# Reordering the last attention pass: a dedicated step list for the final batch and earlier preparation of the last two shared-expert weight chunks

A Trainium2 kernel in raw Bass, reviewed for correctness before it was run.

## The reference

~~~python
import numpy as np
import jax
import jax.numpy as jnp
def _softmax(x, axis=-1):
    return jax.nn.softmax(x, axis=axis)
def _gelu(x):
    return jax.nn.gelu(x, approximate=True)
def _silu(x):
    return jax.nn.silu(x)
def _sigmoid(x):
    return jax.nn.sigmoid(x)
def _layernorm(x, axis=-1, eps=1e-05):
    m = jnp.mean(x, axis=axis, keepdims=True)
    v = jnp.var(x, axis=axis, keepdims=True)
    return (x - m) / jnp.sqrt(v + eps)
def _scatter_add(tgt, idx, src, axis=0):
    return tgt.at[idx].add(src)
def _segment_sum(src, seg, n):
    return jax.ops.segment_sum(src, seg, n)
kernel_name = 'mk_seq_preln_d1_jaxref_r4_d73c2d'
def setup_inputs(seed: int=0):
    np.random.seed(seed)
    _w = jnp.asarray
    def _L0_attn_setup():
        import jax, jax.numpy as jnp
        import numpy as np
        D_MODEL = 256
        NUM_HEADS = 16
        B, S = (1, 1024)
        key = jax.random.key(seed)
        kx, kq, kk, kv, ko = jax.random.split(key, 5)
        std = (1.0 / D_MODEL) ** 0.5
        def trunc(k):
            return std * jax.random.truncated_normal(k, -3.0, 3.0, (D_MODEL, D_MODEL), dtype=jnp.float32)
        return {'x': jax.random.normal(kx, (B, S, D_MODEL), dtype=jnp.float32), 'W_Q': trunc(kq), 'W_K': trunc(kk), 'W_V': trunc(kv), 'W_O': trunc(ko)}
    _L0_attn_in = _L0_attn_setup()
    def _L0_ffn_setup():
        import jax, jax.numpy as jnp
        import numpy as np
        HIDDEN = 256
        MOE_FF = 128
        SHARED_FF = 704
        NUM_EXPERTS = 16
        TOP_K = 2
        NORM_TOPK = True
        key = jax.random.key(seed)
        ks = jax.random.split(key, 8)
        s = 0.02
        return {'layer_input': jax.random.normal(ks[0], (1, 512, HIDDEN), dtype=jnp.float32), 'gate_w': jax.random.normal(ks[1], (NUM_EXPERTS, HIDDEN), dtype=jnp.float32) * s, 'w_gate_up': jax.random.normal(ks[2], (NUM_EXPERTS, HIDDEN, 2 * MOE_FF), dtype=jnp.float32) * s, 'w_down': jax.random.normal(ks[3], (NUM_EXPERTS, MOE_FF, HIDDEN), dtype=jnp.float32) * s, 'shared_w_gate': jax.random.normal(ks[4], (SHARED_FF, HIDDEN), dtype=jnp.float32) * s, 'shared_w_up': jax.random.normal(ks[5], (SHARED_FF, HIDDEN), dtype=jnp.float32) * s, 'shared_w_down': jax.random.normal(ks[6], (HIDDEN, SHARED_FF), dtype=jnp.float32) * s, 'shared_gate_w': jax.random.normal(ks[7], (1, HIDDEN), dtype=jnp.float32) * s}
    _L0_ffn_in = _L0_ffn_setup()
    _d = {'L0_attn_x': _L0_attn_in['x'], 'L0_attn_W_Q': _L0_attn_in['W_Q'], 'L0_attn_W_K': _L0_attn_in['W_K'], 'L0_attn_W_V': _L0_attn_in['W_V'], 'L0_attn_W_O': _L0_attn_in['W_O'], 'L0_ffn_gate_w': _L0_ffn_in['gate_w'], 'L0_ffn_w_gate_up': _L0_ffn_in['w_gate_up'], 'L0_ffn_w_down': _L0_ffn_in['w_down'], 'L0_ffn_shared_w_gate': _L0_ffn_in['shared_w_gate'], 'L0_ffn_shared_w_up': _L0_ffn_in['shared_w_up'], 'L0_ffn_shared_w_down': _L0_ffn_in['shared_w_down'], 'L0_ffn_shared_gate_w': _L0_ffn_in['shared_gate_w']}
    _x0 = _d['L0_attn_x']
    _d['L0_attn_x'] = jax.random.normal(jax.random.fold_in(jax.random.key(seed), 1), (8, 512, 256), dtype=_x0.dtype)
    del _x0
    return _d
def reference(L0_attn_x, L0_attn_W_Q, L0_attn_W_K, L0_attn_W_V, L0_attn_W_O, L0_ffn_gate_w, L0_ffn_w_gate_up, L0_ffn_w_down, L0_ffn_shared_w_gate, L0_ffn_shared_w_up, L0_ffn_shared_w_down, L0_ffn_shared_gate_w):
    def _L0_attn_ref(x, W_Q, W_K, W_V, W_O):
        import jax, jax.numpy as jnp
        import numpy as np
        D_MODEL = 256
        NUM_HEADS = 16
        B, S = (1, 1024)
        Bx, Sx, Dm = x.shape
        H = NUM_HEADS
        d_attn = Dm // H
        Q = x @ W_Q.T
        K = x @ W_K.T
        V = x @ W_V.T
        Q = Q.reshape(Bx, Sx, H, d_attn).transpose(0, 2, 1, 3)
        K = K.reshape(Bx, Sx, H, d_attn).transpose(0, 2, 1, 3)
        V = V.reshape(Bx, Sx, H, d_attn).transpose(0, 2, 1, 3)
        scale = 1.0 / jnp.sqrt(jnp.asarray(d_attn, dtype=x.dtype))
        attn = jnp.einsum('bhqd,bhkd->bhqk', Q, K) * scale
        causal = jnp.tril(jnp.ones((Sx, Sx), dtype=bool))
        attn = jnp.where(causal, attn, jnp.asarray(-jnp.inf, dtype=attn.dtype))
        probs = jax.nn.softmax(attn, axis=-1)
        y = jnp.einsum('bhqk,bhkd->bhqd', probs, V)
        y = y.transpose(0, 2, 1, 3).reshape(Bx, Sx, Dm)
        return y @ W_O.T
    def _L0_ffn_ref(layer_input, gate_w, w_gate_up, w_down, shared_w_gate, shared_w_up, shared_w_down, shared_gate_w):
        import jax, jax.numpy as jnp
        import numpy as np
        HIDDEN = 256
        MOE_FF = 128
        SHARED_FF = 704
        NUM_EXPERTS = 16
        TOP_K = 2
        NORM_TOPK = True
        B, S, D = layer_input.shape
        x = layer_input.reshape(-1, D)
        N = x.shape[0]
        shared = jax.nn.silu(x @ shared_w_gate.T) * (x @ shared_w_up.T) @ shared_w_down.T
        shared = shared * jax.nn.sigmoid(x @ shared_gate_w.T)
        logits = x @ gate_w.T
        probs = jax.nn.softmax(logits.astype(jnp.float32), axis=-1)
        rw, sel = jax.lax.top_k(probs, TOP_K)
        if NORM_TOPK:
            rw = rw / rw.sum(axis=-1, keepdims=True)
        rw = rw.astype(x.dtype)
        combine = jnp.zeros((N, NUM_EXPERTS), x.dtype).at[jnp.arange(N)[:, None], sel].set(rw)
        gu = jnp.einsum('nd,edf->nef', x, w_gate_up)
        g, h = jnp.split(gu, 2, axis=-1)
        h = jax.nn.silu(g) * h
        expert_out = jnp.einsum('nef,efd,ne->nd', h, w_down, combine)
        out = expert_out + shared
        return out.reshape(B, S, D)
    x = L0_attn_x
    x = x + _L0_attn_ref(_layernorm(x, axis=-1), L0_attn_W_Q, L0_attn_W_K, L0_attn_W_V, L0_attn_W_O)
    x = x + _L0_ffn_ref(_layernorm(x, axis=-1), L0_ffn_gate_w, L0_ffn_w_gate_up, L0_ffn_w_down, L0_ffn_shared_w_gate, L0_ffn_shared_w_up, L0_ffn_shared_w_down, L0_ffn_shared_gate_w)
    return x
_drawn_inputs = setup_inputs
def setup_inputs(seed=0):
    import zlib
    import numpy as np
    out = dict(_drawn_inputs(seed))
    spreads = {}
    factors = {'L0_ffn_gate_w': 7.261,
     'L0_ffn_w_gate_up': 6.734,
     'L0_ffn_w_down': 6.73,
     'L0_ffn_shared_w_gate': 4.117,
     'L0_ffn_shared_w_up': 4.06,
     'L0_ffn_shared_w_down': 4.078,
     'L0_ffn_shared_gate_w': 8.0}
    for name, (base, spread) in spreads.items():
        noise = np.random.default_rng([zlib.crc32(name.encode()), seed]).standard_normal(out[name].shape)
        drawn = base * np.exp(spread * noise) if base else spread * noise
        out[name] = jnp.asarray(drawn.astype(out[name].dtype))
    for name, factor in factors.items():
        out[name] = (out[name] * factor).astype(out[name].dtype)
    return out
~~~

## The kernel before

This version passed the check below.

Parts that the change does not touch are left out, as marked.

~~~python
import concourse.bass as bass
from concourse import mybir
from contextlib import ExitStack
P = 128
B, S, D = 8, 512, 256
H, DH = 16, 16
DK = D // P
TB = S // P
NT = B * TB
HU = 8
GH = 4
UNITS = H // HU
GROUPS = HU // GH
STRIP = P // GH
E = 16
LOGITS = E + 1
EPS = 1e-5
NEG = -1.0e30
SCALE = float(DH) ** -0.5
HALVES = 2
SLOTS_U = HU // HALVES
PARTS = 4
ROWS = P // HALVES
PART_M = 3
BANK = 512
PAIRS = 5
PAIR = 2 * BANK
def block_of(head, kt):
    slot, half = divmod(head, HALVES)
    width = (TB - kt) * P
    if kt == 0:
        return slot, half * BANK, width
    if kt == 1:
        return 2 + slot, half * BANK, width
    if kt == 3:
        return 2 + slot, half * BANK + 3 * P, width
    return 4, half * BANK + slot * 2 * P, width
MAX_JOBS = []
for g in range(GROUPS):
    MAX_JOBS += [(qt, (2 * g + s,)) for qt in (3, 2) for s in range(2)] + [(1, (2 * g, 2 * g + 1))]
MAX_JOBS += [(0, (0, 1, 2, 3))]
MAX_SPLIT = [[0, 1, 2, 3, 4, 5], [5, 6, 7, 8, 9, 11]]
BANKS = 8
def phase_steps(it, u, with_max, with_scores, between):
    steps = []
    scored = (it - 1, 1) if u == 0 else (it, 0)
    for g in range(GROUPS):
        for p in range(PAIRS):
            if with_scores:
                steps.append(("S", (*scored, g, p)))
            if with_max:
                steps += [("max", (it, u, n, half)) for n in range(MAX_SPLIT[g][p], MAX_SPLIT[g][p + 1]) for half in range(HALVES)]
            steps += between.get((g, p), [])
    return steps
def steps_of_batch(it):
    before, this, after = it >= 1, it < B, it + 1 < B
    def only(condition, *steps):
        return list(steps) if condition else []
    old, new = it - 1, it + 1
    steps = only(before, ("PV", (old, 1)))
    steps += phase_steps(it, 0, this, before, {(0, 1): only(before, ("oT", (old, 1))),
                                               (0, 3): only(after, ("xT", (new, 0)), ("xT", (new, 1))),
                                               (1, 0): only(after, ("Q", (new, 0))),
                                               (1, 1): only(after, ("K", (new, 0))),
                                               (1, 3): only(before, ("PV", (old, 2)))})
    steps += only(before, ("PV", (old, 3))) + only(this, ("mT", (it, 0)))
    steps += only(after, ("Q", (new, 1))) + only(before, ("oT", (old, 2)), ("oT", (old, 3))) + only(after, ("K", (new, 1)))
    steps += phase_steps(it, 1, this, this, {(0, 1): only(before, ("oTT", (old, 0)), ("oTT", (old, 1))),
                                             (0, 3): only(before, ("O", (old, 0)), ("O", (old, 1)), ("moments_x1", old)),
                                             (1, 0): only(after, ("V", (new, 0))) + only(it == B - 1, ("W", 0)),
                                             (1, 1): only(after, ("V", (new, 1))),
                                             (1, 2): only(it + 2 < B, ("moments_x", it + 2)) + only(it == B - 1, ("W", 1)),
                                             (1, 3): only(this, ("PV", (it, 0)))})
    steps += only(it == B - 1, ("W", 2), ("W", 3)) + only(it >= 2, ("R", old - 1))
    steps += only(before, ("x2T", (old, 0)), ("x2T", (old, 1))) + only(this, ("oT", (it, 0)), ("mT", (it, 1)))
    steps += only(before, ("L", (old, 0)), ("L", (old, 1)))
    steps += only(it == B, ("W", 4), ("W", 5), ("R", old))
    return steps
START_STEPS = [("moments_x", 0)] + [(kind, (0, k)) for kind, k in
                                    (("xT", 0), ("xT", 1), ("Q", 0), ("K", 0), ("Q", 1), ("K", 1), ("V", 0), ("V", 1))] + [("moments_x", 1)]
EMPTIED_BY = {"xT": "dve", "Q": "dve", "K": "dve", "max": "dve", "mT": "act", "V": "act", "oT": "dve", "oTT": "dve",
              "O": "dve", "x2T": "act", "L": "dve"}
BANKS_OF = {"S": HALVES, "PV": 1}
SPLIT_STEPS = ("xT", "Q", "K", "oTT")
class Schedule:
    def __init__(self):
        self.batches = [START_STEPS] + [steps_of_batch(it) for it in range(B + 1)]
        self.steps = [step for part in self.batches for step in part]
        self.place = {step: n for n, step in enumerate(self.steps)}
        assert len(self.place) == len(self.steps)
        self.banked = [(*step, n) for step in self.steps for n in range(BANKS_OF.get(step[0], step[0] in EMPTIED_BY))]
        self.banked_place = {step: n for n, step in enumerate(self.banked)}
        self.totals = {"ready": self.sums(lambda kind: kind in EMPTIED_BY), "hi": self.sums(lambda kind: kind in SPLIT_STEPS)}
        for engine in ("act", "dve"):
            self.totals[engine] = self.sums(lambda kind: EMPTIED_BY.get(kind) == engine)
    def sums(self, counts):
        out = [0]
        for kind, _ in self.steps:
            out.append(out[-1] + bool(counts(kind)))
        return out
    def before(self, what, kind, which):
        return self.totals[what][self.place[kind, which]]
    def upto(self, what, kind, which):
        return self.totals[what][self.place[kind, which] + 1]
    def bank(self, kind, which, n=0):
        return self.banked_place[kind, which, n] % BANKS
    def freed(self, kind, which, n=0):
        if kind == "S":
            b, u, g, p = which
            return "exp", HALVES * (PAIRS * (GROUPS * (UNITS * b + u) + g) + p) + n + 1
        if kind == "PV":
            return "copy", UNITS * GROUPS * which[0] + which[1] + 1
        return EMPTIED_BY[kind], self.upto(EMPTIED_BY[kind], kind, which)
    def bank_before(self, kind, which, n=0):
        place = self.banked_place[kind, which, n] - BANKS
        return self.freed(*self.banked[place]) if place >= 0 else None
def is_number(value, *which):
    return isinstance(value, int) and value in which
class Chain:
    def __init__(self, engine, sem):
        self.engine, self.sem, self.n = engine, sem, 0
    def step(self, instruction):
        instruction.then_inc(self.sem, 1)
        self.n += 1
    def wait(self):
        self.engine.wait_ge(self.sem, self.n)
class Ticks(Chain):
    def __init__(self, engine, sem, tiny):
        super().__init__(engine, sem)
        self.tiny = tiny
    def tick(self):
        if self.n:
            self.wait()
        self.step(self.tiny())
def exact_product(pe, out, stationary, moving, start, stop):
    (s_hi, s_lo), (m_hi, m_lo) = stationary, moving
    pe.matmul(out, s_hi, m_hi, start=start, stop=False)
    pe.matmul(out, s_hi, m_lo, start=False, stop=False)
    return pe.matmul(out, s_lo, m_hi, start=False, stop=stop)
def build_attention(nc, ctx, ident, stacks, projected, w_lo, x, wq, wk, wv, wo, gates, shared_up, shared_down, logits_all, top, index,
                    qk_dram, x1_dram, xn2_dram, xg_dram):
    f32, f32r, bf16 = mybir.dt.float32, mybir.dt.float32r, mybir.dt.bfloat16
    ALU, ACT, AX = mybir.AluOpType, mybir.ActivationFunctionType, mybir.AxisListType
    def sb(name, shape, dt):
        return ctx.enter_context(nc.sbuf_tensor(name, shape, dt))
    def ps(name, shape):
        return ctx.enter_context(nc.psum_tensor(name, shape, f32))
    def sem(name):
        return ctx.enter_context(nc.semaphore(name))
    w_hi = sb("w_hi", [P, 4, DK, D], f32r)
    gates_sb = sb("gates_sb", [P, DK, LOGITS], f32)
    ident16 = sb("ident16", [P, P], bf16)
    mask16 = sb("mask16", [P, P], bf16)
    minus_half = sb("minus_half", [P, TB], f32)
    zeros = sb("zeros", [P, D], f32)
    xb = sb("xb", [P, TB, D], f32)
    xn = sb("xn", [P, TB, D], f32)
    xT_hi = sb("xT_hi", [P, DK, S], f32r)
    xT_lo = sb("xT_lo", [P, DK, S], f32r)
    even = stacks[:, :].rearrange("p (n s t) -> p n s t", n=2 * UNITS, s=SLOTS_U)
    qk = projected[:, :].rearrange("p (u op part t) -> p u op part t", u=UNITS, op=2, part=2)
    qk_sb = [qk[:, u] for u in range(UNITS)]
    q_st = [[even[:, 2 * u], sb(f"q_st{u}", [P, SLOTS_U, S], f32r)] for u in range(UNITS)]
    k_st = [[even[:, 2 * u + 1], sb(f"k_st{u}", [P, SLOTS_U, S], f32r)] for u in range(UNITS)]
    up_parts, down_parts, stage, xn_f, _ = ffn_views(stacks, projected, w_lo)
    chunks = []
    for src, (hi, lo) in ((shared_up, up_parts), (shared_down, down_parts)):
        width = FF if src is shared_up else EW
        for first in range(0, src.shape[1], width):
            cols = slice(first, first + width)
            chunks.append((src[:, cols], hi[:, cols], lo[:, cols]))
    assert len(chunks) == 6
    v_aug = [sb(f"v_aug{n}", [P, TB, H, STRIP], f32) for n in range(2)]
    probs = sb("probs", [P, GROUPS, PAIRS * PAIR], f32)
    wstage = probs[:, 0, 0:4 * DK * D].rearrange("p (n k d) -> p n k d", n=4, k=DK)
    const_rows = probs[0:P // PARTS, 1, 0:2 * SLOTS_U * S].rearrange("p (op n) -> p op n", op=2)
# ... lines 177 to 183 left out
    xn2 = sb("xn2", [P, TB, D], f32)
    x2T = sb("x2T", [P, DK, S], f32)
    stats = [sb(f"stats{n}", [P, TB, 6], f32) for n in range(2)]
    mean_var = [sb(f"mean_var{n}", [P, TB, 2], f32) for n in range(2)]
    rstd = [sb(f"rstd{n}", [P, TB], f32) for n in range(2)]
    pool_scratch, dve_scratch = sb("pool_scratch", [1, 1], f32), sb("dve_scratch", [1, 1], f32)
    ps_w = ps("ps_w", [P, BANKS, BANK])
    weights_in, gates_in = [sem(f"weights_in{n}") for n in range(4)], sem("gates_in")
    w_hi_made, w_lo_made = sem("w_hi_made"), sem("w_lo_made")
    zeros_made, rows_made, const_rows_out = sem("zeros_made"), sem("rows_made"), sem("const_rows_out")
    zero_rows_out = sem("zero_rows_out")
    x_in, xres_in = sem("x_in"), sem("xres_in")
    moments_done = [sem(f"moments_done{n}") for n in range(2)]
    rstd_done, xn_done, xn2_done = sem("rstd_done"), sem("xn_done"), sem("xn2_done")
    work_ready = sem("work_ready")
    freed = {"act": sem("freed_by_act"), "dve": sem("freed_by_dve")}
    hi_done = sem("hi_done")
    stack_out = sem("stack_out")
    stack_in = [sem(f"stack_in{u}") for u in range(UNITS)]
    max_row_in = [sem(f"max_row_in{u}") for u in range(UNITS)]
    scores_ready, exp_done, mask_done = sem("scores_ready"), sem("exp_done"), sem("mask_done")
    pv_done, o_copied = sem("pv_done"), sem("o_copied")
    emptied = {**freed, "exp": exp_done, "copy": o_copied}
    x1_out, xn2_out = sem("x1_out"), sem("xn2_out")
    shared_in, shared_hi, shared_lo = [sem("shared_in0"), sem("shared_in1")], sem("shared_hi"), sem("shared_lo")
    first_in = sem("first_in")
    dve_chain, pool_chain, dve_ticks, pool_ticks = (sem(n) for n in ("dve_chain", "pool_chain", "dve_ticks", "pool_ticks"))
    x_v = x.rearrange("b (t p) d -> b p t d", p=P)
    x1_v = x1_dram.rearrange("(b t p) d -> b p t d", b=B, p=P)
    xn2_v = xn2_dram.rearrange("(b t p) d -> b p t d", b=B, p=P)
    plan = Schedule()
    Q_PARTS, K_PARTS = (0, 0, 1), (0, 1, 0)
    WRITES_U, READS_U = 6, 2
    POOL_CONSTS = 9
    ZERO_DMAS = MOE_TILES // 4
    def stacks_ready(b):
        return 16 * READS_U * (b + 1)
    def rows_ready(b):
        return 16 * HALVES * (b + 1)
    def weight_view(tile, n, u):
        cols = tile[:, u * P:(u + 1) * P]
        return cols.rearrange("p (h d s) -> p h d s", h=HALVES, d=DH) if n < 2 else cols
    def weight_source(n, k, u):
        cols = wstage[:, n, k, u * P:(u + 1) * P]
        return cols.rearrange("p (s h d) -> p h d s", h=HALVES, d=DH) if n < 2 else cols
    block = ctx.enter_context(nc.Block())
    @block.sync
    def _(sp):
        def stack_out_of_sbuf(b, u):
            sp.wait_ge(freed["dve"], plan.freed("K", (b, u))[1])
            if b:
                sp.wait_ge(stack_in[u], stacks_ready(b - 1))
            for op, parts in enumerate((Q_PARTS, K_PARTS)):
                rows = qk_dram[u, op].rearrange("(hd n) s t -> hd s n t", n=PARTS)
                for n, part in enumerate(parts):
                    sp.dma_start(rows[:, :, n, :], qk_sb[u][:, op, part].bitcast(f32)).then_inc(stack_out, 16)
        def stack_back(b, u):
            sp.wait_ge(stack_out, 16 * WRITES_U * (UNITS * b + u + 1))
            if b == 0 and u == 0:
                sp.wait_ge(const_rows_out, 32 * UNITS)
            if b >= 2:
                sp.wait_ge(scores_ready, GROUPS * PAIRS * (UNITS * (b - 2) + u + 1))
            for op, dst in enumerate((q_st[u][b % 2], k_st[u][b % 2])):
                sp.dma_start(dst[:, :, :].bitcast(f32), qk_dram[u, op]).then_inc(stack_in[u], 16)
        def max_rows(b, u):
            sp.wait_ge(freed["act"], plan.freed("mT", (b, u))[1])
            for half in range(HALVES):
                row = half * ROWS + PART_M
                sp.dma_start(q_st[u][b % 2][row:row + 1].bitcast(f32).rearrange("o s t -> o (s t)"),
                             max_row[u][half * SLOTS_U:(half + 1) * SLOTS_U, :].bitcast(f32)).then_inc(max_row_in[u], 16)
        def zero_rows(n):
            if n == 0:
                sp.wait_ge(zeros_made, 1)
            sp.dma_start(xg_dram[n * 4:(n + 1) * 4].rearrange("t p d -> p t d"), zeros[:, :].unsqueeze(1).to_broadcast([P, 4, D])).then_inc(zero_rows_out, 16)
        def shared_weights(n):
            src, hi, _ = chunks[n]
            if n == 0:
                sp.wait_ge(scores_ready, GROUPS * PAIRS * UNITS * (B - 1))
                sp.wait_ge(stack_out, 16 * WRITES_U * UNITS * B)
            if n >= 2:
                sp.wait_ge(shared_lo, n - 1)
            sp.dma_start(stage[:, n % 2, 0:src.shape[1]], src).then_inc(shared_in[n % 2], 16)
        def body(it):
            before, this, after = it >= 1, it < B, it + 1 < B
            if it + 2 < B:
                sp.wait_ge(xn_done, it + 2)
                sp.dma_start(xb[:, :, :], x_v[it + 2]).then_inc(x_in, 16)
            if before:
                if it >= 2:
                    sp.wait_ge(x1_out, 16 * (it - 1))
                    sp.wait_ge(xn2_done, it - 1)
                sp.dma_start(x1[:, :, :], x_v[it - 1]).then_inc(xres_in, 16)
            if after:
                stack_out_of_sbuf(it + 1, 0)
            if this:
                max_rows(it, 0)
            if it == B - 1:
                shared_weights(0)
                shared_weights(1)
                sp.wait_ge(xn2_out, 16)
                sp.dma_start(xn_f, xn2_v[0]).then_inc(first_in, 16)
            if after:
                stack_back(it + 1, 0)
                stack_out_of_sbuf(it + 1, 1)
                stack_back(it + 1, 1)
            if before:
                sp.wait_ge(freed["dve"], plan.freed("O", (it - 1, 1))[1])
                sp.dma_start(x1_v[it - 1], x1[:, :, :]).then_inc(x1_out, 16)
            for n in range(it * 3, min(it * 3 + 3, ZERO_DMAS)):
                zero_rows(n)
            if it == B - 1:
                shared_weights(2)
                shared_weights(3)
            if this:
                max_rows(it, 1)
            if it == B:
                shared_weights(4)
                shared_weights(5)
            if before:
                sp.wait_ge(xn2_done, it)
                sp.dma_start(xn2_v[it - 1], xn2[:, :, :]).then_inc(xn2_out, 16)
        sp.dma_start(xb[:, :, :], x_v[0]).then_inc(x_in, 16)
        for n, w in enumerate((wq, wk, wv, wo)):
            sp.dma_start(wstage[:, n], w).then_inc(weights_in[n], 16)
        sp.dma_start(gates_sb[:, :, :], gates).then_inc(gates_in, 16)
        sp.wait_ge(rows_made, 2)
        for u in range(UNITS):
            for op in range(2):
                sp.dma_start(qk_dram[u, op].rearrange("(hd n) s t -> n hd (s t)", n=PARTS)[PART_M], const_rows[:, op]).then_inc(const_rows_out, 16)
        sp.wait_ge(xn_done, 1)
        sp.dma_start(xb[:, :, :], x_v[1]).then_inc(x_in, 16)
        for u in range(UNITS):
            stack_out_of_sbuf(0, u)
            stack_back(0, u)
        for it in range(B + 1):
            body(it)
        sp.wait_ge(x1_out, 16 * B)
        sp.wait_ge(xn2_out, 16 * B)
        sp.wait_ge(zero_rows_out, 16 * ZERO_DMAS)
        sp.wait_ge(first_in, 16)
    @block.gpsimd
    def _(pool):
        chain = Chain(pool, pool_chain)
        ticks = Ticks(pool, pool_ticks, lambda: pool.tensor_tensor(out=pool_scratch[:, 0:1], in0=minus_half[0:1, 0:1],
                                                                   in1=minus_half[0:1, 0:1], op=ALU.add))
        def layer_norm(n, source, target, apply=True):
            mv = mean_var[n]
            chain.step(pool.tensor_scalar(out=rstd[n][:, :], in0=mv[:, :, 1], scalar1=EPS, scalar2=None, op0=ALU.add))
            chain.wait()
            power = pool.tensor_tensor(out=rstd[n][:, :], in0=rstd[n][:, :], in1=minus_half[:, :], op=ALU.pow)
            if not apply:
                power.then_inc(rstd_done, 1)
                return
            chain.step(power)
            chain.wait()
            ticks.tick()
            for t in range(TB):
                out = pool.tensor_scalar(out=target[:, t, :], in0=source[:, t, :], scalar1=mv[:, t, 0:1],
                                         scalar2=rstd[n][:, t:t + 1], op0=ALU.subtract, op1=ALU.mult)
            return out
        def masks(b, group):
            G, g = b * UNITS * GROUPS + group, group % GROUPS
            for p in range(PAIRS):
                pool.wait_ge(exp_done, HALVES * (PAIRS * G + p + 1))
                ticks.tick()
                v = probs[:, g, p * PAIR:(p + 1) * PAIR]
                for first_col, step, number in [[(0, BANK, 2)], [(0, BANK, 2), (3 * P, BANK, 2)], [(0, 2 * P, 4)]][(p >= 2) + (p >= 4)]:
                    diagonal = v.rearrange("p (k n) -> p k n", n=step)[:, :, first_col:first_col + P]
                    masked = pool.affine_select(out=diagonal, in_=diagonal, compare_op=ALU.is_ge, fill=0.0, base=0,
                                                pattern=[[0, number], [1, P]], channel_multiplier=-1)
                masked.then_inc(mask_done, 1)
        def norm_x(b):
            pool.wait_ge(moments_done[0], b + 1)
            ticks.tick()
            pool.wait_ge(work_ready, plan.upto("ready", "xT", (b - 1, 1)))
            layer_norm(0, xb, xn).then_inc(xn_done, 1)
        def norm_x1(b):
            pool.wait_ge(moments_done[1], b + 1)
            if b:
                pool.wait_ge(xn2_out, 16 * b)
                pool.wait_ge(work_ready, plan.upto("ready", "x2T", (b - 1, 1)))
            ticks.tick()
            if b < B - 1:
                layer_norm(1, x1, xn2).then_inc(xn2_done, 1)
            else:
                layer_norm(1, x1, xn2, apply=False)
        chain.step(pool.memset(minus_half[:, :], -0.5))
        chain.step(pool.memset(ident[:, :], 0.0))
        chain.step(pool.memset(ident16[:, :], 0.0))
        chain.step(pool.memset(mask16[:, :], 0.0))
        chain.wait()
        for m in (ident, ident16):
            chain.step(pool.affine_select(out=m[:, :], in_=m[:, :], compare_op=ALU.not_equal, fill=1.0, base=0,
                                          pattern=[[-1, P]], channel_multiplier=1))
        chain.step(pool.affine_select(out=mask16[:, :], in_=mask16[:, :], compare_op=ALU.is_ge, fill=NEG, base=0,
                                      pattern=[[-1, P]], channel_multiplier=1))
        pool.wait_ge(moments_done[0], 1)
        ticks.tick()
        layer_norm(0, xb, xn, apply=False)
        pool.memset(const_rows[:, 0], 0.0).then_inc(rows_made, 1)
        pool.memset(const_rows[:, 1], 1.0).then_inc(rows_made, 1)
        for n in range(2):
            chain.step(pool.memset(v_aug[n][:, :, :, DH:STRIP], 1.0))
        pool.memset(zeros[:, :], 0.0).then_inc(zeros_made, 1)
        def shared_lower(n):
            _, hi, lo = chunks[n]
            pool.wait_ge(shared_hi, n + 1)
            pool.tensor_tensor(out=lo, in0=stage[:, n % 2, 0:hi.shape[1]], in1=hi.bitcast(f32), op=ALU.subtract).then_inc(shared_lo, 1)
        for it in range(B + 1):
            if it + 1 < B:
                norm_x(it + 1)
            if it >= 1:
                masks(it - 1, 2)
                masks(it - 1, 3)
            if it < B:
                masks(it, 0)
            if it >= 1:
                norm_x1(it - 1)
            if it == B - 1:
                shared_lower(0)
                shared_lower(1)
            if it < B:
                masks(it, 1)
            if it == B - 1:
                shared_lower(2)
                shared_lower(3)
        shared_lower(4)
        shared_lower(5)
    @block.scalar
    def _(act):
        def split_weights(n):
            act.wait_ge(weights_in[n], 16)
            for k in range(DK):
                for u in range(UNITS):
                    act.activation(weight_view(w_hi[:, n, k], n, u), weight_source(n, k, u), ACT.Copy).then_inc(w_hi_made, 1)
        def step(kind, which):
            if kind in EMPTIED_BY and kind not in ("max", "oT", "O", "L"):
                act.wait_ge(work_ready, plan.upto("ready", kind, which))
                bank = ps_w[:, plan.bank(kind, which), :]
            if kind == "xT":
                act.activation(xT_hi[:, which[1], :], bank, ACT.Copy).then_inc(hi_done, 1)
            elif kind == "Q":
                if which[0]:
                    act.wait_ge(stack_out, 16 * WRITES_U * (UNITS * (which[0] - 1) + which[1] + 1))
                act.activation(qk_sb[which[1]][:, 0, 0, :], bank, ACT.Copy, scale=SCALE).then_inc(hi_done, 1)
            elif kind == "K":
                act.activation(qk_sb[which[1]][:, 1, 0, :], bank, ACT.Copy).then_inc(hi_done, 1)
            elif kind == "oTT":
                act.activation(oT_hi[:, which[1], :], bank, ACT.Copy).then_inc(hi_done, 1)
            elif kind == "mT":
                b, u = which
                if b:
                    act.wait_ge(max_row_in[u], rows_ready(b - 1))
                act.activation(max_row[u][:, :], bank[0:HU, :], ACT.Copy).then_inc(freed["act"], 1)
            elif kind == "V":
                b, n = which
                act.activation(v_aug[b % 2][:, 2 * n:2 * n + 2, :, 0:DH], bank.rearrange("p (t h d) -> p t h d", t=2, h=H), ACT.Copy)\
                   .then_inc(freed["act"], 1)
            elif kind == "x2T":
                act.activation(x2T[:, which[1], :], bank, ACT.Copy).then_inc(freed["act"], 1)
            elif kind == "S":
                b, u, g, p = which
                G = GROUPS * (UNITS * b + u) + g
                if p == 0 and G >= GROUPS:
                    act.wait_ge(pv_done, G - GROUPS + 1)
                act.wait_ge(scores_ready, PAIRS * G + p + 1)
                for half in range(HALVES):
                    act.activation(probs[:, g, p * PAIR + half * BANK:p * PAIR + (half + 1) * BANK],
                                   ps_w[:, plan.bank(kind, which, half), :], ACT.Exp).then_inc(exp_done, 1)
            elif kind == "PV":
                b, group = which
                G = UNITS * GROUPS * b + group
                act.wait_ge(pv_done, G + 1)
                if G >= 2:
                    act.wait_ge(work_ready, plan.upto("ready", "oT", ((G - 2) // (UNITS * GROUPS), (G - 2) % (UNITS * GROUPS))))
                act.activation(o_raw[:, G % 2, :], ps_w[:, plan.bank(kind, which), :], ACT.Copy).then_inc(o_copied, 1)
            elif kind == "W":
                hi = chunks[which][1]
                act.wait_ge(shared_in[which % 2], 16 * (which // 2 + 1))
                act.activation(hi, stage[:, which % 2, 0:hi.shape[1]], ACT.Copy).then_inc(shared_hi, 1)
        for n in range(4):
            split_weights(n)
        for part in plan.batches:
            for kind, which in part:
                step(kind, which)
    @block.vector
    def _(dve):
        ticks = Ticks(dve, dve_ticks, lambda: dve.memset(dve_scratch[:, :], 0.0))
        chain = Chain(dve, dve_chain)
        def normalised(n, source, target, done):
            for t in range(TB):
                out = dve.tensor_scalar(out=target[:, t, :], in0=source[:, t, :], scalar1=mean_var[n][:, t, 0:1],
                                        scalar2=rstd[n][:, t:t + 1], op0=ALU.subtract, op1=ALU.mult)
            out.then_inc(done, 1)
        def moments(n, source):
            for t in range(TB):
                chain.step(dve.bn_stats(out=stats[n][:, t, :], in_=source[:, t, :]))
            chain.wait()
            ticks.tick()
            for t in range(TB):
                out = dve.bn_aggr(out=mean_var[n][:, t, :], in_=stats[n][:, t, :])
            out.then_inc(moments_done[n], 1)
        def lower(kind, which, hi_part, lo_part, scale=1.0):
            dve.wait_ge(hi_done, plan.upto("hi", kind, which))
            dve.scalar_tensor_tensor(out=lo_part, in0=ps_w[:, plan.bank(kind, which), :], scalar=scale,
                                     in1=hi_part.bitcast(f32), op0=ALU.mult, op1=ALU.subtract).then_inc(freed["dve"], 1)
        def step(kind, which):
            if kind in ("max", "oT", "O", "L"):
                dve.wait_ge(work_ready, plan.upto("ready", kind, which))
                bank = ps_w[:, plan.bank(kind, which), :]
            if kind == "xT":
# ... lines 495 to 497 left out
            elif kind == "K":
                lower(kind, which, qk_sb[which[1]][:, 1, 0, :], qk_sb[which[1]][:, 1, 1, :])
            elif kind == "oTT":
                lower(kind, which, oT_hi[:, which[1], :], oT_lo[:, which[1], :])
            elif kind == "max":
# ... lines 503 to 505 left out
                dve.tensor_reduce(out=neg_max[u][:, qt, first:first + len(heads)],
                                  in_=bank[:, 0:len(heads) * width].rearrange("p (h n) -> p h n", h=len(heads)),
                                  axis=AX.X, op=ALU.max, negate=True).then_inc(freed["dve"], 1)
            elif kind == "oT":
                dve.wait_ge(freed["dve"], plan.before("dve", kind, which))
                v = bank.rearrange("p (t h c) -> p t h c", t=TB, h=GH)
# ... lines 512 to 522 left out
            elif kind == "moments_x":
                dve.wait_ge(x_in, 16 * (which + 1))
                moments(0, xb)
            elif kind == "moments_x1":
                dve.wait_ge(freed["dve"], plan.freed("O", (which, 1))[1])
                moments(1, x1)
# ... lines 529 to 553 left out
        for n in range(2, 4):
            split_weights(n)
        for kind, which in START_STEPS[1:]:
            step(kind, which)
        for part in plan.batches[1:]:
            for kind, which in part:
                step(kind, which)
    @block.tensor
    def _(pe):
# ... lines 563 to 613 left out
        def p_v(b, group):
            G, g = UNITS * GROUPS * b + group, group % GROUPS
            out = bank_for("PV", (b, group))
            pe.wait_ge(mask_done, PAIRS * (G + 1))
            for kt in range(TB):
                for hh in range(GH):
# ... lines 620 to 629 left out
        def step(kind, which):
# ... lines 631 to 645 left out
            elif kind == "V":
                project_tokens(kind, which, (xT_hi, xT_lo), 2)
            elif kind == "PV":
                b, group = which
                if group == 0:
                    pe.wait_ge(freed["act"], plan.freed("V", (b, 1))[1])
                p_v(b, group)
            elif kind == "oT":
                G = UNITS * GROUPS * which[0] + which[1]
# ... lines 655 to 658 left out
                made.then_inc(work_ready, 1)
            elif kind == "oTT":
                if which[1] == 0:
                    pe.wait_ge(freed["dve"], plan.freed("oT", (which[0], 3))[1])
                transposed(kind, which, o_tok)
            elif kind == "O":
                if which[1] == 0:
                    pe.wait_ge(freed["dve"], plan.freed("oTT", (which[0], 1))[1])
                project_tokens(kind, which, (oT_hi, oT_lo), 3)
            elif kind == "x2T":
                if which[1] == 0:
                    pe.wait_ge(xn2_done, which[0] + 1)
                transposed(kind, which, xn2)
            elif kind == "L":
                if which[1] == 0:
                    pe.wait_ge(freed["act"], plan.freed("x2T", (which[0], 1))[1])
                out = bank_for(kind, which)
                for t in (2 * which[1], 2 * which[1] + 1):
                    for k in range(DK):
                        made = pe.matmul(out[:, (t % 2) * LOGITS:(t % 2 + 1) * LOGITS], x2T[:, k, t * P:(t + 1) * P], gates_sb[:, k, :],
                                         start=k == 0, stop=k == DK - 1)
                made.then_inc(work_ready, 1)
        pe.wait_ge(pool_chain, 7)
        pe.wait_ge(w_lo_made, 2 * DK * UNITS)
        pe.wait_ge(gates_in, 16)
        for kind, which in START_STEPS:
            if (kind, which) == ("V", (0, 0)):
                pe.wait_ge(w_lo_made, 4 * DK * UNITS)
            step(kind, which)
        for part in plan.batches[1:]:
            for kind, which in part:
                step(kind, which)
FF = 704
FT = (FF + P - 1) // P
FF_LAST = FF - (FT - 1) * P
F = 128
EW = DK * 2 * F + D
UP_COLS, DOWN_COLS = DK * 2 * FF, FT * D
MOE_TILES = (2 * B * S + E * (P - 1)) // P
MOE_TILES += -MOE_TILES % 4
MOE_TILES += -MOE_TILES % 8
TILE_PAIRS = MOE_TILES // 2
FOUR = 4
assert TILE_PAIRS % FOUR == 0
X_BANK, UP_BANK, H_BANK, Y_BANK = 0, 2, 4, 6
RANK_BANK, COUNT_BANK = 6, 7
RANK_READ = 4
SLOTS = MOE_TILES * P
HALF = B // 2
PER = E // HALF
# ... lines 709 to 716 left out
def build_ffn(nc, ctx, stacks, projected, w_lo, logits_all, top, index, slots, experts_of_four, weight, gate, x1_dram, xn2_dram, xg_dram, yg_dram, y1_dram,
              ident, experts, out):
    f32, f32r, bf16 = mybir.dt.float32, mybir.dt.float32r, mybir.dt.bfloat16
    ALU, ACT, AX = mybir.AluOpType, mybir.ActivationFunctionType, mybir.AxisListType
    def sb(name, shape, dt=f32):
        return ctx.enter_context(nc.sbuf_tensor(name, shape, dt))
    def sem(name):
        return ctx.enter_context(nc.semaphore(name))
# ... lines 725 to 756 left out
    ps = ctx.enter_context(nc.psum_tensor("ps_f", [P, 8, BANK], f32))
# ... lines 758 to 777 left out
    SCATTERS = 2 * TB * 16
# ... lines 779 to 973 left out
    def _(dve):
# ... lines 975 to 1129 left out
        def second_half(b, more):
            old = b - HALF
            def add_old(t):
                if t == 0:
                    dve.wait_ge(y1_in, 16 * (old + 1))
                add_first(old * 2 * TB + t, t, old * TB + t, y1)
                add_second(old * 2 * TB + t, t, old * TB + t, y1)
            shared(b, more, add_old)
            dve.wait_ge(y_done, TB * (b + 1))
# ... lines 1139 to 1263 left out
def block_program(nc, x, wq, wk, wv, wo, gates, shared_up, shared_down, experts, out):
    f32, i32 = mybir.dt.float32, mybir.dt.int32
    dram = lambda name, shape: nc.dram_tensor(name, shape, f32).ap()
# ... lines 1267 to 1269 left out
    with ExitStack() as whole:
        sb = lambda name, shape, dt: whole.enter_context(nc.sbuf_tensor(name, shape, dt))
# ... lines 1272 to 1284 left out
def kernel(L0_attn_x, L0_attn_W_Q, L0_attn_W_K, L0_attn_W_V, L0_attn_W_O, L0_ffn_gate_w, L0_ffn_w_gate_up, L0_ffn_w_down,
# ... lines 1286 to 1305 left out
    args = [nc.dram_tensor(n, a.shape, mybir.dt.from_np(a.dtype), kind="ExternalInput").ap() for n, a in arrays.items()]
    out = nc.dram_tensor("out", (B, S, D), mybir.dt.float32, kind="ExternalOutput").ap()
# ... lines 1308 to 1311 left out
~~~

## The change

The final pass of the attention pipeline has no next batch to overlap with, so it gets its own step list, `last_steps()`, in place of the general one evaluated at `it == B`. Scores of the second unit start before `PV` of group 1. The routing of the previous batch and the splitting of shared-weight chunks 4 and 5 move from the tail into places where their engines would otherwise wait. The sync queue loads chunks 4 and 5 at the top of the last body. GpSimd computes their low parts before the last layer norm, which shortens the path to the feed-forward part.

~~~diff
--- before.py
+++ after.py
@@ -73,9 +73,15 @@
                                              (1, 3): only(this, ("PV", (it, 0)))})
     steps += only(it == B - 1, ("W", 2), ("W", 3)) + only(it >= 2, ("R", old - 1))
     steps += only(before, ("x2T", (old, 0)), ("x2T", (old, 1))) + only(this, ("oT", (it, 0)), ("mT", (it, 1)))
     steps += only(before, ("L", (old, 0)), ("L", (old, 1)))
-    steps += only(it == B, ("W", 4), ("W", 5), ("R", old))
+    return steps
+def last_steps():
+    b = B - 1
+    scores = [[("S", (b, 1, g, p)) for p in range(PAIRS)] for g in range(GROUPS)]
+    steps = scores[0][0:3] + [("PV", (b, 1)), ("R", b - 1)] + scores[0][3:] + [("oT", (b, 1))] + scores[1][0:2] + [("PV", (b, 2))] + scores[1][2:]
+    steps += [("W", 4), ("oT", (b, 2)), ("W", 5), ("PV", (b, 3)), ("oT", (b, 3)), ("oTT", (b, 0)), ("oTT", (b, 1)), ("O", (b, 0)), ("O", (b, 1))]
+    steps += [("moments_x1", b), ("x2T", (b, 0)), ("x2T", (b, 1)), ("L", (b, 0)), ("L", (b, 1)), ("R", b)]
     return steps
 START_STEPS = [("moments_x", 0)] + [(kind, (0, k)) for kind, k in
                                     (("xT", 0), ("xT", 1), ("Q", 0), ("K", 0), ("Q", 1), ("K", 1), ("V", 0), ("V", 1))] + [("moments_x", 1)]
 EMPTIED_BY = {"xT": "dve", "Q": "dve", "K": "dve", "max": "dve", "mT": "act", "V": "act", "oT": "dve", "oTT": "dve",
@@ -83,9 +89,9 @@
 BANKS_OF = {"S": HALVES, "PV": 1}
 SPLIT_STEPS = ("xT", "Q", "K", "oTT")
 class Schedule:
     def __init__(self):
-        self.batches = [START_STEPS] + [steps_of_batch(it) for it in range(B + 1)]
+        self.batches = [START_STEPS] + [steps_of_batch(it) for it in range(B)] + [last_steps()]
         self.steps = [step for part in self.batches for step in part]
         self.place = {step: n for n, step in enumerate(self.steps)}
         assert len(self.place) == len(self.steps)
         self.banked = [(*step, n) for step in self.steps for n in range(BANKS_OF.get(step[0], step[0] in EMPTIED_BY))]
@@ -267,8 +273,11 @@
             before, this, after = it >= 1, it < B, it + 1 < B
             if it + 2 < B:
                 sp.wait_ge(xn_done, it + 2)
                 sp.dma_start(xb[:, :, :], x_v[it + 2]).then_inc(x_in, 16)
+            if it == B:
+                shared_weights(4)
+                shared_weights(5)
             if before:
                 if it >= 2:
                     sp.wait_ge(x1_out, 16 * (it - 1))
                     sp.wait_ge(xn2_done, it - 1)
@@ -295,11 +304,8 @@
                 shared_weights(2)
                 shared_weights(3)
             if this:
                 max_rows(it, 1)
-            if it == B:
-                shared_weights(4)
-                shared_weights(5)
             if before:
                 sp.wait_ge(xn2_done, it)
                 sp.dma_start(xn2_v[it - 1], xn2[:, :, :]).then_inc(xn2_out, 16)
         sp.dma_start(xb[:, :, :], x_v[0]).then_inc(x_in, 16)
@@ -396,8 +402,11 @@
                 masks(it - 1, 2)
                 masks(it - 1, 3)
             if it < B:
                 masks(it, 0)
+            if it == B:
+                shared_lower(4)
+                shared_lower(5)
             if it >= 1:
                 norm_x1(it - 1)
             if it == B - 1:
                 shared_lower(0)
@@ -406,10 +415,8 @@
                 masks(it, 1)
             if it == B - 1:
                 shared_lower(2)
                 shared_lower(3)
-        shared_lower(4)
-        shared_lower(5)
     @block.scalar
     def _(act):
         def split_weights(n):
             act.wait_ge(weights_in[n], 16)
~~~

## The check

The check is the build for the chip, then a run in the instruction-level simulator with its race detector on. The run must end, and the outputs must be finite and agree with the reference within bounds. The ways it can end:

A. it passes
B. a data race: two accesses to the same memory (SBUF, PSUM or DRAM) that nothing orders, a PSUM bank conflict among them
C. a semaphore race: a wait that different increments can meet, or an increment or clear that is not ordered with a wait and can change what the wait sees
D. deadlock or hang: instructions wait on each other for ever, whether the build finds the cycle, the simulator stops, or the run times out
E. NaN or inf turns up in an output or on the way
F. wrong values: finite, but they differ from the reference by more than the check allows
G. a read of memory that was never written or still holds another tile's data, or an access out of bounds
H. the build refuses the kernel: no space, an operand or instruction that the hardware rules do not allow, or a check of the builder such as low-precision accumulation
I. the chip stops the program with an error

## The review, before the run

**Step coverage.** The old final pass held PV 1–3, ten S, oT 1–3, oTT, O, moments_x1, R(6), x2T, L, W4, W5 and R(7). `last_steps()` holds the same set once each. `steps_of_batch(7)` still emits R(5). The uniqueness assert holds, and bank numbers and the counts on `work_ready`, `hi_done` and `freed` come from `plan`, whose steps TensorE, ScalarE and VectorE walk in the same order.

**PSUM banks.** Number the banked items from the first new S as 0. L1(6) is −1, L0 −2, mT −3, oT(7,0) −4, and x2T is −5 and −6.
- S00 takes 0,1 and waits on the last max banks. S01 waits on x2T, S02 on oT and mT, and PV1 (6) on L0.
- S03 (7,8) waits on L1 and exp S00. oT1 (11) waits on S01. S10 waits on S02. S11 (14,15) waits on the PV1 copy and S03.
- S13 (19,20) waits on oT1 being freed by DVE, and on S10.
- PV3 (24) waits on the PV2 copy, O1 (29) on S14, L0 (32) on PV3, L1 (33) on oT3.

Every wait points backwards in each emptying engine's order. S takes two separately indexed banks, so a changed parity is harmless.

**probs reuse.** S(7,1,0) runs before PV1 but writes group slot 0, while PV1 reads slot 1. Its exp waits for `pv_done` ≥ 30−2+1 = 29, which is PV(7,0) in the previous pass. S10 needs 30, and PV1 precedes it on the PE. Safe.

**o_raw.** PV1, PV2 and PV3 (G = 29, 30, 31) wait for oT of G = 27, 28, 29. All of these come earlier in the plan. Safe.

**Sync queue, GpSimd, ScalarE cycle.** `shared_weights(4)` waits for `shared_lo` ≥ 3 and `shared_weights(5)` for 4. Those come from `shared_lower(2)` and `shared_lower(3)`, which precede `masks(7,2)` and need only W2 and W3 from pass 7. W4 needs `shared_in[0]` ≥ 48, the third load on that semaphore. `shared_lower(4)` and `(5)` follow `masks(7,3)` and need W4 and W5, which ScalarE runs straight after S14 without needing PV3. `norm_x1(7)` now follows them, and nothing they wait for depends on it. The x1 reload sits behind the two loads and feeds only O(7). No cycle.

**stage reuse.** `shared_lo` ≥ n−1 means GpSimd has read chunk n−2. It also means ScalarE has, since `shared_lower` waits for `shared_hi`. No two loads on one `shared_in` semaphore are in flight together.

**R(6) earlier.** On VectorE it now follows L(6,1) directly. R(7) already followed L(7,1) directly there in the passing version, since W is not a VectorE step. The unseen R code must therefore already order itself after L. R(5) and R(6) are separated by two L steps, as R(6) and R(7) were before.

**Tail.** The last LayerNorm still runs moments, `rstd_done`, `xn2_done`, x2T. xn2 reuse is covered by `xn2_out` ≥ 112 and the x2T(6,1) wait. x1 reuse is covered by `x1_out` and `xn2_done`.

**Least trusted place.** `ffn_views(stacks, projected, w_lo)` is hidden. W4, W5 and their low parts are now written before O(7) has read weight 3. Previously the sync queue loaded these chunks only after O(7,1) was freed.
- If a low down part covered `w_lo[:, 3]`, it would now race with O.
- The sizes make that unlikely. Stacks plus projected give 8192 + 4096 = 12288 columns. Up parts take 5632, down 3072, stage 1536 and xn_f 1024, 11264 in all.
- A 1536-column view from the start of `w_lo` covers exactly weights 0–2. Their last reader, V(7,1), finished two passes earlier, and ScalarE waited on it.
- Stacks and projected were released by the chunk 0 waits on `scores_ready` and `stack_out`.

**Numerics and shapes.** No arithmetic, shape or dtype changes. Every bank read is still written by the same step.

Chances: A 84%, B 7%, C 1%, D 4%, E 0.5%, F 2%, G 0.5%, H 0.5%, I 0.5%.

Forecast: A

## The result

The version passed the check. It also gave the right result on a Trainium2 chip.

## An earlier try

An earlier version of this change read memory that it had not written, or went out of bounds:

~~~text
RuntimeError: Attempt to read data for sbuf tensor top (id: 12) accessed memory that's partially uninitialized
~~~

From that version to this one:

~~~diff
--- before.py
+++ after.py
@@ -72,19 +72,19 @@
                                              (1, 2): only(it + 2 < B, ("moments_x", it + 2)) + only(it == B - 1, ("W", 1)),
                                              (1, 3): only(this, ("PV", (it, 0)))})
     steps += only(it == B - 1, ("W", 2), ("W", 3)) + only(it >= 2, ("R", old - 1))
     steps += only(before, ("x2T", (old, 0)), ("x2T", (old, 1))) + only(this, ("oT", (it, 0)), ("mT", (it, 1)))
     steps += only(before, ("L", (old, 0)), ("L", (old, 1)))
     return steps
 def last_steps():
     b = B - 1
     scores = [[("S", (b, 1, g, p)) for p in range(PAIRS)] for g in range(GROUPS)]
-    steps = scores[0][0:3] + [("PV", (b, 1))] + scores[0][3:] + [("oT", (b, 1))] + scores[1][0:2] + [("PV", (b, 2))] + scores[1][2:]
+    steps = scores[0][0:3] + [("PV", (b, 1)), ("R", b - 1)] + scores[0][3:] + [("oT", (b, 1))] + scores[1][0:2] + [("PV", (b, 2))] + scores[1][2:]
     steps += [("W", 4), ("oT", (b, 2)), ("W", 5), ("PV", (b, 3)), ("oT", (b, 3)), ("oTT", (b, 0)), ("oTT", (b, 1)), ("O", (b, 0)), ("O", (b, 1))]
     steps += [("moments_x1", b), ("x2T", (b, 0)), ("x2T", (b, 1)), ("L", (b, 0)), ("L", (b, 1)), ("R", b)]
     return steps
 START_STEPS = [("moments_x", 0)] + [(kind, (0, k)) for kind, k in
                                     (("xT", 0), ("xT", 1), ("Q", 0), ("K", 0), ("Q", 1), ("K", 1), ("V", 0), ("V", 1))] + [("moments_x", 1)]
 EMPTIED_BY = {"xT": "dve", "Q": "dve", "K": "dve", "max": "dve", "mT": "act", "V": "act", "oT": "dve", "oTT": "dve",
               "O": "dve", "x2T": "act", "L": "dve"}
 BANKS_OF = {"S": HALVES, "PV": 1}
 SPLIT_STEPS = ("xT", "Q", "K", "oTT")
~~~

## Which parts matter

Each of these was run through the same check:

- the change without its part at lines 87 to 87 (from `self.batches = [START_STEPS] + [steps_of_batch(it) for it in range(B +`) of the kernel before: deadlocked ("DeadlockException: Deadlock detected! / simulate(): machine quiescent with 21 timeline(s) still parked — deadlock: /   core 0 I-1345: parked on SemWait { wait: SyncWait { sync_type: semaphore, id: 136, ant_name: Some("shared_hi"), wait_mode: sem_ge_imm, wait_value: Some(5), wait_reg: None }, receive_overhead_ns: 35 }")
- the change without its part at lines 271 to 271 (from `if before:`) of the kernel before: deadlocked ("DeadlockException: Deadlock detected! / simulate(): machine quiescent with 17 timeline(s) still parked — deadlock: /   core 0 I-1341: parked on SemWait { wait: SyncWait { sync_type: semaphore, id: 136, ant_name: Some("shared_hi"), wait_mode: sem_ge_imm, wait_value: Some(5), wait_reg: None }, receive_overhead_ns: 35 }")

## Why

**Every step must appear in the list.** `last_steps()` replaces the whole pass at `it == B`, so anything the general list emitted there has to be written out again. The earlier try left out `("R", b - 1)`. In the version before, that step came from `only(it >= 2, ("R", old - 1))`, which at `it == B` is `R(6)`.

The run then stopped with "accessed memory that's partially uninitialized" on `top`. Adding that one step is the only difference between the two versions shown. `assert len(self.place) == len(self.steps)` catches a repeated step, not a missing one. `R` is also in neither `EMPTIED_BY` nor `BANKS_OF`, so no planned count changes when it is missing.

**The new list must be in the plan.** With line 87 left as it was, `steps_of_batch(B)` supplies the last pass, and that list no longer holds `W4` and `W5`. GpSimd still reaches `shared_lower(4)`, which executes `pool.wait_ge(shared_hi, n + 1)` with value 5. ScalarE has only `W0` to `W3`, so the count stops at 4. The run deadlocked on `shared_hi` with `wait_value: Some(5)`.

**Chunks 4 and 5 must be loaded before `W4` and `W5` can run.**
- On ScalarE, `W4` comes after the last exp and before the copy of `PV(7,3)` and both `oTT` steps. It waits for `shared_in[0]` ≥ 48, which is three loads of 16.
- The sync queue provides the third load at the top of its last body, before `plan.freed("O", (it - 1, 1))[1]`.
- Without the insertion at line 271 the run again deadlocked on `shared_hi` at 5. The later calls are removed by a separate part, so no load of chunks 4 and 5 was left.
- Had the loads stayed at their old place, reading gives a cycle: the sync queue waits for `O(7,1)` before loading, and `O(7,1)` needs `oTT`, which follows `W4` on ScalarE (not run).

**GpSimd order.** `shared_lower(4)` and `(5)` come after `masks(7,2)` and `masks(7,3)`. On ScalarE, the copy of `PV(7,2)` precedes `W4`, and that product waits for `mask_done` through `masks(7,2)`. Putting `shared_lower(4)` ahead of `masks(7,2)` would therefore close a cycle (not run).

**`stage`.** `sp.wait_ge(shared_lo, n - 1)` is 3 for chunk 4 and 4 for chunk 5. By then GpSimd has read chunks 2 and 3 respectively. ScalarE has too, because each `shared_lower` waits for `shared_hi` first.

**`probs`.** `S(7,1,0)` now starts before `PV(7,1)`, but writes slot 0 while `PV(7,1)` reads slot 1. Its exp waits for `pv_done` ≥ 30 − 2 + 1 = 29, the count after `PV(7,0)`. `S(7,1,1)` needs 30, and `PV(7,1)` precedes it on TensorE.

**Counts and banks.** The formulas for `exp`, `copy`, `scores_ready`, `pv_done` and `mask_done` assume that S and PV run in index order, and the new list keeps that order. With two PV steps swapped, the formulas for `copy` and `pv_done` would no longer match the order of the steps (not run). The counts on `work_ready`, `hi_done`, `freed["act"]` and `freed["dve"]` and the bank numbers of these steps come from `plan`, which is rebuilt from the new list.

**What the evidence does not settle.** `ffn_views`, the body of `R` and the TensorE score code are left out. That chunks 4 and 5 avoid the fourth part of `w_lo`, still read by `O(7)`, rests on the clean race-detector run and on a size estimate. No run isolates the GpSimd move or the earlier position of `R(6)`.

## On a chip

The version also gave the right result on a Trainium2 chip. That run does not settle whether other timings or inputs would agree. The Trainium skill's PSUM page says that near the edge of a collision reads can return wrong data even without the error, so a run that ends without the error does not by itself prove the bank ordering, and a right result covers only the timing of that run. For that the argument rests on the waits in the code and the race detector.

## The review in hindsight

The forecast was right. The deciding step was the first one: the review listed the old pass with "R(6)" and "R(7)", and found "the same set once each" in `last_steps()`. That is exactly where the earlier try failed.

The second step that mattered was the walk through the sync queue, GpSimd and ScalarE. It counted "`shared_in[0]` ≥ 48, the third load on that semaphore" and placed `W4` ahead of the copy of `PV(7,3)`. Both deadlocked variants break that chain.

One point needs care in reading. "The uniqueness assert holds" is true and stands beside the coverage claim, but that assert says nothing about a missing step. In the review, the hand-made list is what closes the point.

The worry about `w_lo[:, 3]` was named as the least trusted place and argued from sizes, since the views are left out. The clean run agrees with it, but does not show where the views lie.

## What to carry to other kernels

When a general step list is replaced by a special one for the last trip, list everything the general one emitted there, including work left over from an earlier batch, and compare item by item. A uniqueness assert and counts rebuilt from the list do not notice a missing step that carries no count. When a load, its conversion and its consumer sit on three in-order queues, check that each is still present and that nothing ahead of it on its queue waits, directly or through the other queues, for it or for something behind it. Two of the runs deadlocked because one link of such a chain was missing.
